# A change to a kernel

A Trainium2 kernel in raw Bass. Each change is traced through the code before it is run; then its result is given, and at the end why.

## The inputs

From the reference program:

~~~python
kernel_name = 'mk_flamingo_gated_d1_seqx_r2_9a1a53'
~~~

The reference program's inputs, by name, type and shape:

~~~text
x: float32 [8, 512, 512]
ctx_1024: float32 [8, 512, 512]
g_xattn: float32 [1]
g_ffn: float32 [1]
L0_xattn_w_sim: float32 [1536]
L0_xattn_b_sim: float32 [1]
L0_xattn_W_qv: float32 [2048, 512]
L0_xattn_b_qv: float32 [512]
L0_ffn_Wq: float32 [512, 512]
L0_ffn_Wk: float32 [512, 512]
L0_ffn_Ws: float32 [512, 40]
L0_ffn_Wd: float32 [512, 40]
L0_ffn_Wv: float32 [5, 512, 64]
L0_ffn_Wo: float32 [5, 64, 512]
~~~

## The kernel

This version passes the check below. Parts that the changes do not touch are left out, as marked.

~~~python
from contextlib import ExitStack
import concourse.bass as bass
from concourse import mybir
F32 = mybir.dt.float32
F32R = mybir.dt.float32r
I32 = mybir.dt.int32
BF16 = mybir.dt.bfloat16
ALU = mybir.AluOpType
ACT = mybir.ActivationFunctionType
AX_X = mybir.AxisListType.X
P = 128
EPS = 1e-5
PASSES = ((0, 0), (0, 1), (1, 0))
def mean_rstd(dve, part, stats, size, mean, work, rstd, done, count):
# ... lines 15 to 21 left out
    elif part == 1:
        written(2)
        dve.tensor_scalar(mean, both[:, 0], 0.5, None, ALU.mult).then_inc(done, 1)
        dve.tensor_scalar(var, both[:, 1], 1.0 / size, EPS, ALU.mult, ALU.add).then_inc(done, 1)
        dve.tensor_tensor(diff, diff, diff, ALU.mult).then_inc(done, 1)
    elif part == 2:
        written(5)
        dve.scalar_tensor_tensor(var, diff, 0.25, var, ALU.mult, ALU.add).then_inc(done, 1)
    elif part == 3:
        written(6)
        dve.tensor_scalar(guess.bitcast(I32), var.bitcast(I32), 1, None, ALU.logical_shift_right).then_inc(done, 1)
    elif part == 4:
        written(7)
        dve.tensor_scalar(rstd.bitcast(I32), guess.bitcast(I32), -1.0, float(0x5F3759DF), ALU.mult,
                          ALU.add).then_inc(done, 1)
    else:
        written(part + 3)
        if part % 3 == 2:
            dve.tensor_tensor(guess, rstd, rstd, ALU.mult).then_inc(done, 1)
        elif part % 3 == 0:
            dve.scalar_tensor_tensor(guess, guess, -0.5, var, ALU.mult, ALU.mult).then_inc(done, 1)
        else:
            dve.scalar_tensor_tensor(rstd, guess, 1.5, rstd, ALU.add, ALU.mult).then_inc(done, 1)
ROOT_PARTS = 14
ROOT_STEPS = 17
def cross_attention(nc, x, ctx, ctx_t, g_xattn, w_sim, w_sim_cols, b_sim, w_qv, b_qv, x1, x1_norm, x1_stats, stage, spare,
                    ahead):
    B, T, D = x.shape
    NT, ND = T // P, D // P
    assert NT == ND == 4
    with ExitStack() as mem:
        def sb(name, shape, dt=F32):
# ... lines 54 to 58 left out
        w1_row = sb("w1_row", [P, D])
# ... lines 60 to 62 left out
        gate = sb("gate", [P, 1])
        gate_raw = sb("gate_raw", [P, 1])
        bias_row = sb("bias_row", [P, D])
        we_raw, wc_raw = spare[:, 0], spare[:, 1]
        wh = sb("wh", [P, 2, ND, D], F32R)
        weh = sb("weh", [P, 2, ND, D], F32R)
        wec = sb("wec", [P, 2, ND, D], F32R)
        x_sb = sb("x_sb", [P, NT, D])
# ... lines 71 to 74 left out
        c_t2 = sb("c_t2", [P, 2, ND, T], F32R)
        c_2 = sb("c_2", [P, 2, NT, D], F32R)
        a_sb = sb("a_sb", [P, 2, T])
        junk = a_sb
        h_t2 = sb("h_t2", [P, 2, ND, T], F32R)
        eh_t2 = sb("eh_t2", [P, 2, ND, T], F32R)
        tmp = sb("tmp", [P, ND, T])
# ... lines 82 to 91 left out
        rden = sb("rden", [P, NT])
# ... lines 93 to 114 left out
        gate_ready = sem("gate_ready")
        bias_ready = sem("bias_ready")
# ... lines 117 to 123 left out
        ct_hi = sem("ct_hi")
        ct_lo = sem("ct_lo")
# ... lines 126 to 128 left out
        newton = sem("newton")
# ... lines 130 to 133 left out
        ew1_ready = sem("ew1_ready")
        ew1_biased = sem("ew1_biased")
# ... lines 136 to 145 left out
        rden_ready = sem("rden_ready")
        a_ready = sem("a_ready")
# ... lines 148 to 154 left out
        eh_hi = sem("eh_hi")
        eh_lo = sem("eh_lo")
# ... lines 157 to 173 left out
        def cast_hi(act, pair, k, operand):
            return act.activation(pair[:, 0, k, :], operand[:, k, :], ACT.Copy)
        def take_lo(eng, pair, k, operand):
            return eng.tensor_tensor(pair[:, 1, k, :], operand[:, k, :], pair[:, 0, k, :].bitcast(F32), ALU.subtract)
        def stage_loaded(eng, b, t, use):
            eng.wait_ge(slot_loaded[t], b * (3 * 16) + use * 16 - 16)
        def first_x_loaded(eng, t):
            eng.wait_ge(slot_loaded[t], 16)
        def ctx_source(eng, b, t, first):
            if first:
                eng.wait_ge(c0_loaded[t], 16)
                return weh_raw
            stage_loaded(eng, b, t, 2)
            return stage
        def ctx_t_source(eng, b, k, first):
            if first:
                eng.wait_ge(ct0_loaded[k], 16)
                return x_sb
            stage_loaded(eng, b, k, 1)
            return stage
        e_sb = stage
        wh_raw, weh_raw = we_raw, wc_raw
        block = mem.enter_context(nc.Block())
        @block.sync
        def _(sp):
            def load_x(b, first=False, second=False):
                for t in range(NT):
                    if second:
                        sp.wait_ge(et_ps, t + 1)
                        sp.wait_ge(ew1_ready, t + 1)
                    elif not first:
                        sp.wait_ge(c_lo, b * NT - NT + t + 1)
                    sp.dma_start(stage[:, t, :], of(x_dram, b)[:, t, :]).then_inc(slot_loaded[t], 16)
            def load_ctx_t(b):
                for k in range(ND):
                    sp.wait_ge(et_ps, b * NT + k + 1)
                    sp.wait_ge(ew1_ready, b * NT + k + 1)
                    sp.dma_start(stage[:, k, :], of(ct_dram, b)[:, k, :]).then_inc(slot_loaded[k], 16)
            def load_ctx(b):
                for t in range(NT):
                    sp.wait_ge(ct_lo, b * ND + t + 1)
                    sp.dma_start(stage[:, t, :], of(c_dram, b)[:, t, :]).then_inc(slot_loaded[t], 16)
            def load_first_ctx_t():
                for k in range(ND):
                    sp.dma_start(x_sb[:, k, :], of(ct_dram, 0)[:, k, :]).then_inc(ct0_loaded[k], 16)
            def load_first_ctx():
                for t in range(NT):
                    sp.dma_start(weh_raw[:, t, :], of(c_dram, 0)[:, t, :]).then_inc(c0_loaded[t], 16)
            def load_residual(b):
                sp.dma_start(x_sb[:], of(x_dram, b)).then_inc(res_loaded, 16)
            def store(b, t):
                sp.wait_ge(x1_ready, b * NT + t + 1)
                sp.dma_start(of(x1_dram, b)[:, t, :], x_sb[:, t, :]).then_inc(x1_stored, 16)
            def next_loads(b, more):
                load_ctx_t(b + 1)
                load_ctx(b + 1)
                for t in range(NT - 2):
                    store(b, t)
                if more:
                    load_x(b + 2)
                for t in range(NT - 2, NT):
                    store(b, t)
                sp.wait_ge(x1_stored, (b + 1) * NT * 16)
                sp.wait_ge(x1_stats_done, (b + 1) * NT)
                load_residual(b + 1)
            load_x(0, True)
            sp.dma_start(w_cols[:], w_sim_cols).then_inc(cols_loaded, 16)
            load_first_ctx_t()
            sp.dma_start(w1_row[:], w_sim[0:D].partition_broadcast(P)).then_inc(dots_loaded, 16)
            sp.dma_start(bsim_col[:], b_sim.partition_broadcast(P)).then_inc(dots_loaded, 16)
            load_first_ctx()
            sp.dma_start(gate_raw[:], g_xattn.partition_broadcast(P)).then_inc(bias_loaded, 16)
            sp.dma_start(bias_row[:], b_qv.partition_broadcast(P)).then_inc(bias_loaded, 16)
            sp.dma_start(wh_raw[:], w_blocks[1]).then_inc(wh_loaded, 16)
            load_x(1, second=True)
            sp.wait_ge(ct_lo, ND)
            load_residual(0)
            sp.wait_ge(c_lo, NT)
            sp.dma_start(weh_raw[:], w_blocks[2]).then_inc(weh_loaded, 16)
            sp.wait_ge(w_lo, ND)
            sp.dma_start(we_raw[:], w_blocks[0]).then_inc(wraw_loaded, 16)
            sp.wait_ge(w_lo, 2 * ND)
            sp.dma_start(wc_raw[:], w_blocks[3]).then_inc(wraw_loaded, 16)
            with sp.Fori(0, B - 2) as b:
                next_loads(b, True)
            next_loads(B - 2, False)
            sp.wait_ge(c_lo, B * NT)
            sp.dma_start(stage[:], of(x1_dram, 0)).then_inc(ahead_loaded, 16)
            sp.wait_ge(wec_ready, B * ND)
            for buffer, weight in zip((we_raw, wc_raw), ahead):
                sp.dma_start(buffer[:, :, 0:weight.shape[1]], weight.rearrange("(k p) n -> p k n", p=P)).then_inc(ahead_loaded, 16)
            for t in range(NT):
                store(B - 1, t)
            sp.wait_ge(x1_stored, B * NT * 16)
            sp.wait_ge(ahead_loaded, 3 * 16)
        @block.gpsimd
        def _(pool):
            pool.memset(ident[:], 0.0).then_inc(ident_ready, 1)
            pool.memset(ones[:], 1.0).then_inc(ident_ready, 1)
            pool.wait_ge(ident_ready, 2)
            pool.affine_select(out=ident[:], in_=ident[:], compare_op=ALU.not_equal, fill=1.0, base=0,
                               pattern=[[-1, P]], channel_multiplier=1).then_inc(ident_ready, 1)
            def ctx_lo(b, first=False):
# ... lines 277 to 294 stand in the diff
                if t == 0:
# ... lines 296 to 313 stand in the diff
            return ps_s[:, 0, :].rearrange("p (k t) -> p k t", k=ND) if t % 2 else ps_t[:]
        @block.scalar
        def _(act):
            def copy_e(b, t):
                act.wait_ge(et_ps, b * NT + t + 1)
                act.activation(e_t[:, :, t * P:(t + 1) * P], turned_e(t), ACT.Copy).then_inc(et_copied, 1)
            def ctx_t_hi(b, k, first):
                cast_hi(act, c_t2, k, ctx_t_source(act, b, k, first)).then_inc(ct_hi, 1)
            def scaled_e_hi(b, k):
                act.wait_ge(es_ready, b * ND + k + 1)
                act.activation(es_t2[:, 0, k, :], tmp[:, k, :], ACT.Copy).then_inc(es_hi, 1)
            def ctx_hi(b, first):
                for t in range(NT):
                    cast_hi(act, c_2, t, ctx_source(act, b, t, first)).then_inc(c_hi, 1)
            def weights_hi(pair, raw, loaded, tiles):
                act.wait_ge(loaded, 16)
                for k in tiles:
                    cast_hi(act, pair, k, raw).then_inc(w_hi, 1)
            def rows_hi(b, tiles):
                for k in tiles:
                    act.activation(e_t2[:, 0, k, :], e_t[:, k, :], ACT.Copy).then_inc(et_hi, 1)
            def softmax_exp(b, t):
                act.wait_ge(nmax_ready, b * NT + t + 1)
                if t >= 2:
                    act.wait_ge(at_ps, b * NT + t - 1)
                act.activation(a_sb[:, t % 2, :], ps_s[:, t % 2, :], ACT.Exp, bias=nmax[:, t:t + 1],
                               accum_out=den[:, t:t + 1]).then_inc(a_exp, 1)
# ... lines 341 to 357 stand in the diff
            def softmax(b):
                for t in range(NT + 1):
                    if t < NT:
                        softmax_exp(b, t)
                    if t:
                        probs_hi(b, t - 1)
            def attended(b, first, more):
                if not first:
                    act.wait_ge(feat_ps, b * NT)
                    rows_hi(b, range(ND))
                for k in range(ND):
                    act.wait_ge(ht_ps, b * ND + k + 1)
                    act.activation(h_t2[:, 0, k, :], ps_h[:, k % 2, :], ACT.Copy).then_inc(ht_hi, 1)
                    if k == 0:
                        act.wait_ge(b_dve, b * 6 + 4)
                        act.activation(bexp[:], mtot[:], ACT.Exp, bias=ngmax[:, 0:1],
                                       accum_out=bsum[:, 0:1]).then_inc(bexp_ready, 1)
                    act.wait_ge(eh_ready, b * ND + k + 1)
                    act.activation(eh_t2[:, 0, k, :], tmp[:, k, :], ACT.Copy).then_inc(eh_hi, 1)
                for k in range(ND):
                    act.wait_ge(wec_ready, b * ND + k + 1)
                    act.activation(wec[:, 0, k, :], tmp[:, k, :], ACT.Copy).then_inc(wec_hi, 1)
                    if more and k in (1, 2):
                        if k == 1:
                            act.wait_ge(hc_ready, b * ND + ND)
                            act.wait_ge(et_lo, b * ND + ND)
                        copy_e(b + 1, k - 1)
            def front(b):
                for t in range(2, NT):
                    copy_e(b, t)
                for k in range(ND):
                    ctx_t_hi(b, k, False)
                    scaled_e_hi(b, k)
                ctx_hi(b, False)
            def first_front():
                for k in range(ND):
                    ctx_t_hi(0, k, True)
                for t in range(NT):
                    copy_e(0, t)
                for k in range(ND):
# ... lines 398 to 403 stand in the diff
            attended(0, True, True)
            with act.Fori(0, B - 2) as b:
                front(b + 1)
                softmax(b + 1)
                attended(b + 1, False, True)
            front(B - 1)
            softmax(B - 1)
            attended(B - 1, False, False)
        @block.vector
        def _(dve):
            def row_stats(b, t, first=False):
                if first:
                    first_x_loaded(dve, t)
                else:
                    stage_loaded(dve, b, t, 0)
                dve.bn_stats(stats[:, t, :], stage[:, t, :]).then_inc(stats_done, 1)
            def root(b, part):
                if part == 0:
                    dve.wait_ge(stats_done, b * NT + NT)
                mean_rstd(dve, part, stats[:], D, mean[:], work[:], rstd[:], newton, b * ROOT_STEPS)
            def normalise_x(b, t):
                if t == 0:
                    dve.wait_ge(newton, b * ROOT_STEPS + ROOT_STEPS)
                dve.tensor_scalar(e_sb[:, t, :], e_sb[:, t, :], mean[:, t:t + 1], rstd[:, t:t + 1],
                                  ALU.subtract, ALU.mult).then_inc(e_ready, 1)
            def row_dot(b, t):
                dve.wait_ge(e_ready, b * NT + t + 1)
                if t >= 2:
                    dve.wait_ge(ew1_ready, b * NT + t - 1)
# ... lines 433 to 441 stand in the diff
                dve.tensor_scalar(tmp[:, k, :], e_t[:, k, :], w3_col[:, k:k + 1], w2_col[:, k:k + 1],
                                  ALU.mult, ALU.add).then_inc(es_ready, 1)
# ... lines 444 to 452 stand in the diff
                if not first:
                    row_dots(b)
                dve.wait_ge(et_copied, b * NT + NT)
                if first:
                    dve.wait_ge(cols_loaded, 16)
                scaled_e(b, 0, first)
                for k in range(ND):
# ... lines 460 to 472 stand in the diff
            def row_max(b, t):
# ... lines 474 to 482 stand in the diff
            def probs_lo(b, t):
                dve.wait_ge(at_hi, b * NT + t + 1)
                dve.tensor_tensor(a_t2[:, 1, :, t * P:(t + 1) * P], ps_t[:],
                                  a_t2[:, 0, :, t * P:(t + 1) * P].bitcast(F32), ALU.subtract).then_inc(at_lo, 1)
            def row_totals(b):
                dve.wait_ge(nmax_ready, b * NT + NT)
                dve.wait_ge(ew1_biased, b + 1)
                dve.scalar_tensor_tensor(mtot[:], nmax[:], -1.0, ew1[:], ALU.mult, ALU.add).then_inc(b_dve, 1)
            def row_totals_max(b):
# ... lines 492 to 518 stand in the diff
                root_after = {2: range(7), 3: range(7, ROOT_PARTS)}
                row_max(b, 0)
                row_max(b, 1)
                for t in range(NT):
                    normalise(b, t)
                    if 2 <= t + 1 < NT:
                        row_max(b, t + 1)
                    if t == NT - 1:
                        row_totals(b)
                    if more:
                        for t_next in stats_after.get(t, ()):
                            row_stats(b + 1, t_next)
                        for part in root_after.get(t, ()):
                            root(b + 1, part)
                    probs_lo(b, t)
                    if t == 0:
                        residual(b - 1, 2)
                    if t == 1:
                        x1_row_stats(b - 1, 2)
                row_totals_max(b)
            def row_share(b, k):
                dve.tensor_tensor_reduce(out=junk[:, k % 2, :], in0=e_t[:, k, :], in1=ps_b[:], scale=1.0, scalar=0.0,
                                         op0=ALU.mult, op1=ALU.add, accum_out=hc[:, k:k + 1]).then_inc(hc_ready, 1)
            def attended(b, first, more):
                dve.wait_ge(b_pe, b * 4 + 1)
                dve.tensor_reduce(gmax[:], ps_b[0:1, 0:P], AX_X, ALU.max, negate=True).then_inc(b_dve, 1)
                if not first:
                    residual(b - 1, NT - 1)
                    x1_row_stats(b - 1, NT - 1)
                for k in range(ND):
                    if k == 0:
                        dve.wait_ge(b_pe, b * 4 + 2)
                        dve.tensor_copy(ngmax[:], ps_b[:, 0:1]).then_inc(b_dve, 1)
                    elif k == 1:
                        dve.wait_ge(b_pe, b * 4 + 3)
                        dve.reciprocal(rtot[:], ps_b[:, 0:1]).then_inc(b_dve, 1)
                        dve.wait_ge(b_dve, b * 6 + 5)
                        dve.tensor_scalar(batt[:], bexp[:], rtot[:, 0:1], None, ALU.mult).then_inc(b_dve, 1)
                    dve.wait_ge(ht_hi, b * ND + k + 1)
                    dve.tensor_tensor(h_t2[:, 1, k, :], ps_h[:, k % 2, :], h_t2[:, 0, k, :].bitcast(F32),
                                      ALU.subtract).then_inc(ht_lo, 1)
                    dve.tensor_tensor(tmp[:, k, :], ps_h[:, k % 2, :], e_t[:, k, :], ALU.mult).then_inc(eh_ready, 1)
                    if more and k < ND - 1:
                        normalise_x(b + 1, k)
                    if k == ND - 2:
                        dve.wait_ge(b_pe, b * 4 + 4)
                        row_share(b, 0)
                for k in range(1, ND):
                    if k >= 2:
                        dve.wait_ge(hc_ready, b * ND + k - 1)
                    row_share(b, k)
                if more:
                    normalise_x(b + 1, ND - 1)
                dve.wait_ge(wraw_loaded, 2 * 16)
                for k in range(ND + 1):
                    if k < ND:
                        dve.wait_ge(hc_ready, b * ND + k + 1)
                        dve.wait_ge(eh_lo, b * ND + k + 1)
                        dve.scalar_tensor_tensor(tmp[:, k, :], wc_raw[:, k, :], hc[:, k:k + 1], we_raw[:, k, :],
                                                 ALU.mult, ALU.add).then_inc(wec_ready, 1)
                    if k:
                        dve.wait_ge(wec_hi, b * ND + k)
                        take_lo(dve, wec, k - 1, tmp).then_inc(wec_lo, 1)
                if not first:
                    keep_stats(b - 1)
                    dve.wait_ge(all_stats_done, b)
            def residual(b, t):
                dve.wait_ge(xb_ready, b * NT + t + 1)
                dve.wait_ge(feat_ps, b * NT + t + 1)
                dve.scalar_tensor_tensor(x_sb[:, t, :], ps_f[:, t % 2, :], gate[:, 0:1], x_sb[:, t, :],
                                         ALU.mult, ALU.add).then_inc(x1_ready, 1)
            def x1_row_stats(b, t):
                dve.wait_ge(x1_ready, b * NT + t + 1)
                dve.bn_stats(x1_stats[:, t, :], x_sb[:, t, :]).then_inc(x1_stats_done, 1)
            def keep_stats(b):
                dve.wait_ge(x1_stats_done, b * NT + NT)
                dve.tensor_scalar(all_stats[:, bass.ds(b * NT, NT), :], x1_stats[:], 1.0, None,
                                  ALU.mult).then_inc(all_stats_done, 1)
            for t in range(NT):
                row_stats(0, t, True)
            for part in range(ROOT_PARTS):
# ... lines 600 to 611 stand in the diff
                front(b + 1, False)
                softmax(b + 1, True)
                attended(b + 1, False, True)
            front(B - 1, False)
            softmax(B - 1, False)
            attended(B - 1, False, False)
            before = slice(0, (B - 1) * NT)
            for part in range(ROOT_PARTS):
                mean_rstd(dve, part, all_stats[:], D, all_mean[:], all_work[:], x1_norm[:, 0, before], x1_newton, 0)
            dve.wait_ge(x1_newton, ROOT_STEPS)
            dve.scalar_tensor_tensor(x1_norm[:, 1, before], all_mean[:], -1.0, x1_norm[:, 0, before], ALU.mult,
                                     ALU.mult).then_inc(x1_newton, 1)
            for t in range(NT):
                residual(B - 1, t)
                x1_row_stats(B - 1, t)
            dve.wait_ge(x1_newton, ROOT_STEPS + 1)
            dve.wait_ge(x1_stats_done, B * NT)
        @block.tensor
        def _(pe):
            pe.wait_ge(ident_ready, 3)
            def product(out, left, right, start, stop, ready=None):
                n = 0
                for k in range(ND):
                    if ready:
                        ready(k)
                    for l, r in PASSES:
                        n += 1
                        last = pe.matmul(out, left(l, k), right(r, k), start=start and n == 1,
                                         stop=stop and n == ND * len(PASSES))
                return last
            def turn_e(b, t):
                pe.wait_ge(e_ready, b * NT + t + 1)
                if t >= 2:
                    pe.wait_ge(et_copied, b * NT + t - 1)
                for k in range(ND):
                    last = pe.transpose(turned_e(t)[:, k, :], e_sb[:, t, k * P:(k + 1) * P], ident[:])
                last.then_inc(et_ps, 1)
            def scores(b, t):
                def ready(k):
                    pe.wait_ge(es_lo, b * ND + k + 1)
                    pe.wait_ge(ct_lo, b * ND + k + 1)
                if t >= 2:
                    pe.wait_ge(a_exp, b * NT + t - 1)
                product(ps_s[:, t % 2, :], lambda l, k: es_t2[:, l, k, t * P:(t + 1) * P],
                        lambda r, k: c_t2[:, r, k, :], True, True, ready if t == 0 else None).then_inc(s_ready, 1)
            def turn_a(b, t):
                pe.wait_ge(a_ready, b * NT + t + 1)
                if t == 0:
                    pe.wait_ge(et_copied, b * NT + NT)
                else:
                    pe.wait_ge(at_lo, b * NT + t)
                for k in range(NT):
                    last = pe.transpose(ps_t[:, k, :], a_sb[:, t % 2, k * P:(k + 1) * P], ident[:])
                last.then_inc(at_ps, 1)
            def attend(b, k):
                if k == 0:
                    pe.wait_ge(at_lo, b * NT + NT)
                    pe.wait_ge(c_lo, b * NT + NT)
                if k >= 2:
                    pe.wait_ge(eh_ready, b * ND + k - 1)
                product(ps_h[:, k % 2, :], lambda l, j: c_2[:, l, j, k * P:(k + 1) * P],
                        lambda r, j: a_t2[:, r, j, :], True, True).then_inc(ht_ps, 1)
            def row_weights(b, step):
                if step == 0:
                    pe.wait_ge(b_dve, b * 6 + 2)
                    pe.transpose(ps_b[0:1, 0:P], pmax[:], ident[:]).then_inc(b_pe, 1)
                elif step == 1:
                    pe.wait_ge(b_dve, b * 6 + 3)
                    pe.matmul(ps_b[:, 0:1], ones[0:1, :], gmax[:], start=True, stop=True).then_inc(b_pe, 1)
                elif step == 2:
                    pe.wait_ge(bexp_ready, b + 1)
                    pe.matmul(ps_b[:, 0:1], ones[:], bsum[:], start=True, stop=True).then_inc(b_pe, 1)
                else:
                    pe.wait_ge(b_dve, b * 6 + 6)
# ... lines 686 to 689 left out
            def feats(b, t, part):
                out = ps_f[:, t % 2, :]
                cols = slice(t * P, (t + 1) * P)
                if part == 0:
# ... lines 694 to 696 left out
                    product(out, lambda l, k: h_t2[:, l, k, cols], lambda r, k: wh[:, r, k, :], True, False,
                            lambda k: pe.wait_ge(ht_lo, b * ND + k + 1))
                elif part == 1:
                    pe.wait_ge(w_lo, 2 * ND)
                    product(out, lambda l, k: eh_t2[:, l, k, cols], lambda r, k: weh[:, r, k, :], False, False,
                            lambda k: pe.wait_ge(eh_lo, b * ND + k + 1))
# ... lines 703 to 732 left out
            with pe.Fori(0, B - 1) as b:
# ... lines 734 to 738 left out
def expert_attention(nc, x1, x1_norm, x1_stats, stage, spare, g_ffn, wk, wo, out):
    B, T, D = x1.shape
    NT, ND = T // P, D // P
    H, DH = 8, 64
# ... lines 743 to 798 left out
    ORDER = [what[:2] for n in range(CUT, CUT + STEPS) for what in parts_at(n) + parts_at(n - STEPS) if what[2] == 0]
# ... lines 800 to 803 left out
    with ExitStack() as mem:
        def sb(name, shape, dt=F32):
# ... lines 806 to 809 left out
        gate = sb("gate_2", [P, 1])
# ... lines 811 to 838 left out
        rden = sb("rden_2", [P, H, NT])
# ... lines 840 to 845 left out
        gate_ready = sem("gate_ready")
# ... lines 847 to 882 left out
        rden_ready = sem("rden_ready")
# ... lines 884 to 925 left out
        def _(sp):
            def load_x1(b):
                sp.dma_start(stage[:], of(x1_dram, b)).then_inc(x1_loaded, 16)
# ... lines 929 to 952 left out
            with sp.Fori(0, B - 2) as b:
# ... lines 954 to 958 left out
        def _(pool):
# ... lines 960 to 968 left out
            def mix_values(b, p, first=False):
# ... lines 970 to 977 left out
                for e in range(E):
                    pool.tensor_tensor(v_tmp[:] if e else acc, xv[:, :, e, :].unsqueeze(2).broadcast_to(shape),
                                       pick[:, 0, e, :, 2 * p:2 * p + 2].unsqueeze(3).broadcast_to(shape),
                                       ALU.mult).then_inc(v_steps, 1)
# ... lines 982 to 993 left out
            def rest(b, first=False):
                for p in range(1, PAIRS):
                    mix_values(b, p, first)
                for p in range(LAST_PAIR - 1):
                    mix_sums(b, p)
            mix_values(0, 0, True)
            rest(0, True)
            with pool.Fori(0, B - 1) as b:
                mix_sums(b, LAST_PAIR - 1)
                mix_values(b + 1, 0)
                rest(b + 1)
            mix_sums(B - 1, LAST_PAIR - 1)
        @block.scalar
        def _(act):
            def take_weights(name):
                for k in range(weights[name].shape[2]):
                    if name not in LOADED:
                        act.wait_ge(w_loaded[name][k], 16)
                    act.activation(weight_tile(name, 0, k), passing(name, k), ACT.Copy).then_inc(w_hi[name], 1)
            def normalise(b, tiles, first):
                act.wait_ge(norm_ready, b + 1)
                if not first:
                    act.wait_ge(x1_loaded, b * 16)
                for t in tiles:
                    act.activation(stage[:, t, :], stage[:, t, :], ACT.Identity, bias=norm[:, 1, t:t + 1],
                                   scale=norm[:, 0, t:t + 1]).then_inc(y_act, 1)
# ... lines 1020 to 1026 left out
            def probs_copy(b, n, first):
# ... lines 1028 to 1031 left out
                act.activation(pt[:, h % 4, :, t * P:(t + 1) * P],
                               ps_s[:, n % BANKS, :].rearrange("p (k t) -> p k t", k=NT), ACT.Copy).then_inc(pt_ready, 1)
            def out_copy(b, p, first):
# ... lines 1035 to 1037 left out
                act.activation(o_t[:], ps_o[:], ACT.Copy).then_inc(o_ready, 1)
            def part_hi(b, name, n, first):
                ps = ps_r[:, bank_of((name, n)), :]
                if name == "turn_y":
# ... lines 1042 to 1044 left out
                    act.activation(y_t2[:, 0, :, n * P:(n + 1) * P], ps.rearrange("p (k t) -> p k t", k=ND),
                                   ACT.Copy).then_inc(yt_hi, 1)
                elif name == "experts":
# ... lines 1048 to 1051 left out
                    act.activation(logits[:, :, :, n * H:(n + 1) * H],
                                   ps[:, NV:NX].rearrange("p (s h e) -> p s e h", s=2, h=H),
                                   ACT.Copy).then_inc(logits_ready, 1)
                    act.activation(xv[:, n], ps[:, 0:NV].rearrange("p (e k) -> p e k", e=E),
                                   ACT.Copy).then_inc(xv_ready, 1)
                elif name == "q":
                    act.wait_ge(q_ps, b * PAIRS + n + 1)
                    act.activation(q2[:, n % 2, 0, :], ps, ACT.Copy, scale=SCALE).then_inc(q_hi, 1)
                elif name == "k":
                    act.wait_ge(k_ps, b * PAIRS + n + 1)
                    act.activation(k2[:, n % 2, 0, :], ps, ACT.Copy).then_inc(k_hi, 1)
                elif name == "turn_z":
                    act.wait_ge(zt_ps, b * KZ + n + 1)
                    act.activation(z_t2[:, 0, n, :], ps, ACT.Copy).then_inc(zt_hi, 1)
            def step(b, n, part, first=False):
                if part == 0:
# ... lines 1068 to 1070 left out
                    if n % 2 == 0:
                        for before in (n - 2, n - 1):
                            if 0 <= before < STEPS:
                                probs_copy(b, before, first)
# ... lines 1075 to 1080 left out
                if n in NORMALISE_TILES:
                    normalise(b, NORMALISE_TILES[n], first)
                if n == GATES_AT:
                    act.wait_ge(logits_ready, b * NT + NT)
                    act.activation(sig[:], logits[:, 0], ACT.Exp, scale=-1.0).then_inc(sig_exp, 1)
            for n in range(EARLY - STEPS, EARLY):
# ... lines 1087 to 1091 left out
                if n == 0:
                    act.wait_ge(gate_loaded, 16)
                    act.activation(gate[:], gate_raw[:], ACT.Tanh).then_inc(gate_ready, 1)
            with act.Fori(0, B - 1) as b:
# ... lines 1096 to 1103 left out
        def _(dve):
            def last_norm(part):
                last = slice((B - 1) * NT, B * NT)
                if part < ROOT_PARTS:
                    mean_rstd(dve, part, x1_stats[:], D, last_mean[:], last_work[:], x1_norm[:, 0, last], last_newton, 0)
                else:
                    dve.wait_ge(last_newton, ROOT_STEPS)
                    dve.scalar_tensor_tensor(x1_norm[:, 1, last], last_mean[:], -1.0, x1_norm[:, 0, last], ALU.mult,
                                             ALU.mult).then_inc(last_newton, 1)
            def take_norm(b, first):
                if not first:
                    dve.wait_ge(last_newton, ROOT_STEPS + 1)
                    dve.wait_ge(y_act, b * NT)
                dve.tensor_scalar(norm[:], x1_norm[:, :, bass.ds(b * NT, NT)], 1.0, None, ALU.mult).then_inc(norm_ready, 1)
            def row_max(b, n):
                dve.wait_ge(s_ready, b * STEPS + n + 1)
                dve.tensor_reduce(nmax[:, n:n + 1], ps_s[:, n % BANKS, :], AX_X, ALU.max, negate=True).then_inc(nmax_ready, 1)
            def row_maxima(b, n):
                if n % 2 == 0:
                    row_max(b, n)
                    row_max(b, n + 1)
            def mix_product(b, h):
# ... lines 1126 to 1134 left out
                dve.tensor_tensor(out, ps[:, :, a, :].unsqueeze(2).broadcast_to(shape),
                                  coef[:, h].unsqueeze(3).broadcast_to(shape), ALU.mult).then_inc(z_dve, 1)
# ... lines 1137 to 1144 left out
            def row_sums(b, p):
                dve.wait_ge(p_exp, b * STEPS + PAIR * p + PAIR)
                heads = slice(2 * p, 2 * p + 2)
                dve.reciprocal(rden[:, heads, :], den[:, heads, :]).then_inc(rden_ready, 1)
            def coefficients(b, p):
                heads = slice(2 * p, 2 * p + 2)
                dve.wait_ge(rden_ready, b * PAIRS + p + 1)
                if p == 0:
                    dve.wait_ge(mask_ready, b + 1)
                dve.tensor_tensor(coef[:, heads], pick[:, 1, :, :, heads].rearrange("p e t h -> p h t e"),
                                  rden[:, heads, :].unsqueeze(3).broadcast_to([P, 2, NT, E]),
                                  ALU.mult).then_inc(coef_ready, 1)
            def part_lo(b, name, n):
# ... lines 1158 to 1163 left out
                elif name == "q":
                    dve.wait_ge(q_hi, b * PAIRS + n + 1)
                    dve.scalar_tensor_tensor(q2[:, n % 2, 1, :], ps, SCALE, q2[:, n % 2, 0, :].bitcast(F32), ALU.mult,
                                             ALU.subtract).then_inc(q_lo, 1)
                elif name == "k":
# ... lines 1169 to 1171 left out
                elif name == "turn_z":
# ... lines 1173 to 1175 left out
                elif name == "result":
                    if n == 0:
                        dve.wait_ge(xres_loaded, b * 16 + 16)
                        dve.wait_ge(gate_ready, 1)
                    dve.wait_ge(res_ps, b * NT + n + 1)
                    dve.scalar_tensor_tensor(x_res[:, n, :], ps, gate[:, 0:1], x_res[:, n, :],
                                             ALU.mult, ALU.add).then_inc(out_ready, 1)
# ... lines 1183 to 1202 left out
            def invert(b):
                dve.wait_ge(gates, b * GATES + 4)
                dve.reciprocal(sig[:], sig[:]).then_inc(gates, 1)
            def route_values(b, first):
# ... lines 1207 to 1209 left out
                dve.scalar_tensor_tensor(pick[:, 0].rearrange("p e t h -> p e (t h)"), logits[:, 0], 1.5, sig[:],
                                         ALU.is_lt, ALU.mult).then_inc(pick_ready, 1)
# ... lines 1212 to 1215 left out
            def step(b, n, part, first=False):
# ... lines 1217 to 1225 left out
                if part == 3:
# ... lines 1227 to 1231 left out
                    if n == GATES_AT + 4:
                        invert(b)
# ... lines 1234 to 1249 left out
            for n in range(EARLY - STEPS, EARLY):
# ... lines 1251 to 1257 left out
                if 0 <= n <= ROOT_PARTS:
                    last_norm(n)
            with dve.Fori(0, B - 1) as b:
# ... lines 1261 to 1271 left out
        def _(pe):
            pe.wait_ge(ident_ready, 1)
            def wait_read(b, what):
# ... lines 1275 to 1277 left out
                elif name == "experts":
                    pe.wait_ge(logits_ready, b * NT + n + 1)
                    pe.wait_ge(xv_ready, b * NT + n + 1)
                elif name == "q":
                    pe.wait_ge(q_lo, b * PAIRS + n + 1)
                elif name == "k":
                    pe.wait_ge(k_lo, b * PAIRS + n + 1)
                elif name == "turn_o":
                    pe.wait_ge(z_dve, b * H + 2 * n + 2)
                elif name == "turn_z":
# ... lines 1288 to 1290 left out
            def wait_bank(b, what, first, last):
                place = ORDER.index(what) - RING
                while True:
                    before = ORDER[place]
                    offset = (before in AHEAD) - (what in AHEAD) - (place < 0)
                    if not (first and offset < 0) and not (last and offset > 0):
                        wait_read(b + offset, before)
# ... lines 1298 to 1303 left out
            def shared_part(b, name, n, part, parts, first, last):
# ... lines 1305 to 1307 left out
                if name == "turn_y":
                    pe.wait_ge(y_act, b * NT + n + 1)
                    for k in range(ND):
                        end = pe.transpose(ps[:, k * P:(k + 1) * P], stage[:, n, k * P:(k + 1) * P], ident[:])
                    end.then_inc(yt_ps, 1)
                elif name in "qk":
# ... lines 1314 to 1325 left out
                elif name == "experts":
# ... lines 1327 to 1337 left out
                elif name == "turn_o":
# ... lines 1339 to 1342 left out
                elif name == "turn_z":
# ... lines 1344 to 1388 left out
            def step(b, n, part, first=False, last=False):
                if part == 0 and 0 <= n < STEPS and n % 2 == 0:
                    scores(b, n, first)
                if part == 1 and n % 2 == 0:
                    for before in (n - 2, n - 1):
                        if 0 <= before < STEPS:
                            turn_probs(b, before)
# ... lines 1396 to 1404 left out
            with pe.Fori(0, B - 1) as b:
# ... lines 1406 to 1412 left out
def program(nc, x, ctx, ctx_t, g_xattn, g_ffn, w_sim, w_sim_cols, b_sim, w_qv, b_qv, wq, wk, w_vsd, wo, x1, out):
    B, T, D = x.shape
    with ExitStack() as mem:
        x1_norm, x1_stats, stage, spare = (
            mem.enter_context(nc.sbuf_tensor(name, shape, F32)) for name, shape in (
                ("x1_norm", [P, 2, B * T // P]), ("x1_stats", [P, T // P, 6]), ("stage", [P, T // P, D]),
                ("spare", [P, 2, D // P, D])))
        cross_attention(nc, x, ctx, ctx_t, g_xattn, w_sim, w_sim_cols, b_sim, w_qv, b_qv, x1, x1_norm, x1_stats, stage, spare,
                        (w_vsd, wq))
        expert_attention(nc, x1, x1_norm, x1_stats, stage, spare, g_ffn, wk, wo, out)
def kernel(x, ctx_1024, g_xattn, g_ffn, L0_xattn_w_sim, L0_xattn_b_sim, L0_xattn_W_qv, L0_xattn_b_qv,
# ... lines 1424 to 1429 left out
    D = x.shape[2]
# ... lines 1431 to 1458 left out
~~~

## The check

Each version is built for the chip and then run in the instruction-level simulator with its race detector on. The run must end, and the outputs must be finite and agree with the reference within bounds. A version can fail by a data race, a semaphore race, a deadlock, NaN or inf, wrong values, a read of memory that it has not written, or a refusal by the build. The simulator fills memory that was never written with NaN and refuses most reads of bytes that still belong to an earlier tile. The race detector takes semaphore waits and drains, with what follows from them, as order. Queue order serves between TensorE's matmuls and transposes, except in the row-tile case below; on another engine it does not order a compute instruction's write after an earlier compute instruction's read, whatever the distance. It also counts as data races, when nothing orders them, two engines on one PSUM bank and 32-partition quadrant, reads included; two matmuls from different row tiles of one tiling mode into one bank and quadrant; and two Pool instructions in which different Q7 cores both read or both write the same 16 partitions, the cores being counted from each operand's start partition. A wait on an engine's compute instruction covers its earlier compute instructions. Most reads of SBUF or PSUM bytes last written under another tensor's name are refused, padding included.

## Change 1, to the kernel above

~~~diff
--- before.py
+++ after.py
@@ -277,18 +277,20 @@
                 for t in range(NT):
                     pool.wait_ge(c_hi, b * NT + t + 1)
                     take_lo(pool, c_2, t, weh_raw if first else stage).then_inc(c_lo, 1)
-            def weight_lo(pair, raw, before):
-                for k in range(ND):
+            def weight_lo(pair, raw, before, tiles):
+                for k in tiles:
                     pool.wait_ge(w_hi, before + k + 1)
                     take_lo(pool, pair, k, raw).then_inc(w_lo, 1)
             def rows_lo(b):
                 for k in range(ND):
                     pool.wait_ge(et_hi, b * ND + k + 1)
                     take_lo(pool, e_t2, k, e_t).then_inc(et_lo, 1)
+            def scaled_lo(b, k):
+                pool.wait_ge(eh_hi, b * ND + k + 1)
+                take_lo(pool, eh_t2, k, tmp).then_inc(eh_lo, 1)
             def rest(b):
                 for k in range(ND):
-                    pool.wait_ge(eh_hi, b * ND + k + 1)
-                    take_lo(pool, eh_t2, k, tmp).then_inc(eh_lo, 1)
+                    scaled_lo(b, k)
                     if k:
                         add_bias(b, k - 1)
             def add_bias(b, t):
@@ -296,18 +298,26 @@
                     pool.wait_ge(bias_ready, 1)
                     pool.wait_ge(res_loaded, b * 16 + 16)
                 pool.tensor_tensor(x_sb[:, t, :], x_sb[:, t, :], bias_row[:], ALU.add).then_inc(xb_ready, 1)
+            pool.wait_ge(ew1_biased, 1)
+            ctx_lo(0, True)
+            weight_lo(wh, wh_raw, 0, (0, 1))
+            pool.wait_ge(newton, 2 * ROOT_STEPS)
+            weight_lo(wh, wh_raw, 0, (2, 3))
+            weight_lo(weh, weh_raw, ND, range(ND))
             for k in range(ND):
-                pool.wait_ge(ct_hi, k + 1)
-                take_lo(pool, c_t2, k, x_sb).then_inc(ct_lo, 1)
-            ctx_lo(0, True)
-            weight_lo(wh, wh_raw, 0)
+                scaled_lo(0, k)
             rows_lo(0)
-            weight_lo(weh, weh_raw, ND)
-            with pool.Fori(0, B - 1) as b:
-                rest(b)
-                ctx_lo(b + 1)
-                add_bias(b, NT - 1)
-                rows_lo(b + 1)
+            add_bias(0, 0)
+            add_bias(0, 1)
+            add_bias(0, 2)
+            ctx_lo(1)
+            add_bias(0, NT - 1)
+            rows_lo(1)
+            with pool.Fori(0, B - 2) as b:
+                rest(b + 1)
+                ctx_lo(b + 2)
+                add_bias(b + 1, NT - 1)
+                rows_lo(b + 2)
             rest(B - 1)
             add_bias(B - 1, NT - 1)
         def turned_e(t):
@@ -341,17 +351,24 @@
             def probs_hi(b, t):
                 act.wait_ge(at_ps, b * NT + t + 1)
                 act.activation(a_t2[:, 0, :, t * P:(t + 1) * P], ps_t[:], ACT.Copy).then_inc(at_hi, 1)
+            def normalise(b, t):
+                act.wait_ge(rden_ready, b * NT + t + 1)
+                act.activation(a_sb[:, t % 2, :], a_sb[:, t % 2, :], ACT.Copy, scale=rden[:, t:t + 1]).then_inc(a_ready, 1)
             def first_softmax():
                 softmax_exp(0, 0)
+                normalise(0, 0)
                 weights_hi(wh, wh_raw, wh_loaded, (0, 1))
+                probs_hi(0, 0)
                 softmax_exp(0, 1)
-                probs_hi(0, 0)
+                normalise(0, 1)
                 weights_hi(wh, wh_raw, wh_loaded, (2, 3))
+                probs_hi(0, 1)
                 softmax_exp(0, 2)
-                probs_hi(0, 1)
+                normalise(0, 2)
                 rows_hi(0, (0, 1))
+                probs_hi(0, 2)
                 softmax_exp(0, 3)
-                probs_hi(0, 2)
+                normalise(0, 3)
                 rows_hi(0, (2, 3))
                 probs_hi(0, 3)
                 weights_hi(weh, weh_raw, weh_loaded, range(ND))
@@ -398,6 +415,8 @@
                     scaled_e_hi(0, k)
                 act.wait_ge(bias_loaded, 2 * 16)
                 act.activation(gate[:], gate_raw[:], ACT.Tanh).then_inc(gate_ready, 1)
+                act.wait_ge(gate_ready, 1)
+                act.activation(bias_row[:], bias_row[:], ACT.Copy, scale=gate[:, 0:1]).then_inc(bias_ready, 1)
                 ctx_hi(0, True)
             first_front()
             first_softmax()
@@ -433,9 +452,9 @@
                 dve.tensor_tensor_reduce(out=junk[:, t % 2, :], in0=e_sb[:, t, :], in1=w1_row[:], scale=1.0,
                                          scalar=0.0, op0=ALU.mult, op1=ALU.add,
                                          accum_out=ew1[:, t:t + 1]).then_inc(ew1_ready, 1)
-            def ctx_t_lo(b, k):
+            def ctx_t_lo(b, k, first):
                 dve.wait_ge(ct_hi, b * ND + k + 1)
-                take_lo(dve, c_t2, k, stage).then_inc(ct_lo, 1)
+                take_lo(dve, c_t2, k, x_sb if first else stage).then_inc(ct_lo, 1)
             def scaled_e(b, k, first):
                 if not first:
                     dve.wait_ge(wec_lo, b * ND - ND + k + 1)
@@ -444,9 +463,11 @@
             def scaled_e_lo(b, k):
                 dve.wait_ge(es_hi, b * ND + k + 1)
                 take_lo(dve, es_t2, k, tmp).then_inc(es_lo, 1)
-            def row_dots(b, begin=0):
-                for t in range(begin, NT):
+            def row_dots(b):
+                for t in range(NT):
                     row_dot(b, t)
+                bias_dots(b)
+            def bias_dots(b):
                 dve.wait_ge(ew1_ready, b * NT + NT)
                 dve.tensor_scalar(ew1[:], ew1[:], bsim_col[:, 0:1], None, ALU.add).then_inc(ew1_biased, 1)
             def front(b, first):
@@ -460,13 +481,13 @@
                     if k + 1 < ND:
                         scaled_e(b, k + 1, first)
                     if not first:
-                        ctx_t_lo(b, k)
+                        ctx_t_lo(b, k, False)
+                    elif k < 2:
+                        ctx_t_lo(b, k + 2, True)
                     scaled_e_lo(b, k)
                     if k == 0 and not first:
                         residual(b - 1, 0)
-                if first:
-                    row_dots(b, 2)
-                else:
+                if not first:
                     residual(b - 1, 1)
                     x1_row_stats(b - 1, 0)
                     x1_row_stats(b - 1, 1)
@@ -474,9 +495,11 @@
                 dve.wait_ge(s_ready, b * NT + t + 1)
                 dve.tensor_reduce(nmax[:, t:t + 1], ps_s[:, t % 2, :], AX_X, ALU.max, negate=True).then_inc(
                     nmax_ready, 1)
-            def normalise(b, t):
+            def invert(b, t):
                 dve.wait_ge(a_exp, b * NT + t + 1)
                 dve.reciprocal(rden[:, t:t + 1], den[:, t:t + 1]).then_inc(rden_ready, 1)
+            def normalise(b, t):
+                invert(b, t)
                 dve.wait_ge(rden_ready, b * NT + t + 1)
                 dve.tensor_scalar(a_sb[:, t % 2, :], a_sb[:, t % 2, :], rden[:, t:t + 1], None,
                                   ALU.mult).then_inc(a_ready, 1)
@@ -492,27 +515,32 @@
                 dve.wait_ge(b_dve, b * 6 + 1)
                 dve.reduce_max(pmax[:], mtot[:], AX_X).then_inc(b_dve, 1)
             def first_softmax():
+                row_dot(0, 0)
                 row_max(0, 0)
+                row_dot(0, 1)
+                invert(0, 0)
+                row_dot(0, 2)
+                row_dot(0, 3)
+                bias_dots(0)
+                row_max(0, 1)
+                probs_lo(0, 0)
+                invert(0, 1)
                 row_stats(1, 0)
-                normalise(0, 0)
-                row_max(0, 1)
+                row_max(0, 2)
                 row_stats(1, 1)
-                probs_lo(0, 0)
-                normalise(0, 1)
+                probs_lo(0, 1)
+                invert(0, 2)
                 row_stats(1, 2)
+                row_max(0, 3)
                 row_stats(1, 3)
-                row_max(0, 2)
-                probs_lo(0, 1)
-                normalise(0, 2)
-                for part in range(4):
+                probs_lo(0, 2)
+                invert(0, 3)
+                row_totals(0)
+                for part in range(5):
                     root(1, part)
-                row_max(0, 3)
-                probs_lo(0, 2)
-                normalise(0, 3)
-                row_totals(0)
                 probs_lo(0, 3)
                 row_totals_max(0)
-                for part in range(4, ROOT_PARTS):
+                for part in range(5, ROOT_PARTS):
                     root(1, part)
             def softmax(b, more):
                 stats_after = {0: (0, 1), 1: (2, 3)}
@@ -600,12 +628,10 @@
                 root(0, part)
             for t in range(NT):
                 normalise_x(0, t)
+            for k in range(2):
+                ctx_t_lo(0, k, True)
+            front(0, True)
             dve.wait_ge(dots_loaded, 2 * 16)
-            for t in range(2):
-                row_dot(0, t)
-            front(0, True)
-            dve.wait_ge(gate_ready, 1)
-            dve.tensor_scalar(bias_row[:], bias_row[:], gate[:, 0:1], None, ALU.mult).then_inc(bias_ready, 1)
             first_softmax()
             attended(0, True, True)
             with dve.Fori(0, B - 2) as b:
~~~

### Trace

1. Hunks in order.
- Pool: `weight_lo` takes `tiles`; new `scaled_lo` (eh_hi, eh_lo, tmp, eh_t2); `rest` uses it.
- Pool main: the c_t2 low parts (ct_hi, ct_lo, x_sb) leave. New are `wait_ge(ew1_biased, 1)` and `wait_ge(newton, 2 * ROOT_STEPS)`. Batch 0 is unrolled with `scaled_lo(0, k)` before `rows_lo(0)`, and the loop runs B - 2 trips with shifted indices.
- ScalarE: new `normalise` (rden_ready, a_sb, rden, a_ready); `first_softmax` interleaves it.
- ScalarE first front: the bias_row scaling by gate (gate_ready, bias_ready) arrives from VectorE.
- VectorE: `ctx_t_lo` gains `first`, reading x_sb; `row_dots` is split, with `bias_dots`; `front` issues ctx_t_lo for tiles 2 and 3 and drops its row dots; `invert` is split from `normalise`.
- VectorE `first_softmax`: all four `row_dot(0, t)` now stand among the row maxima, and the normalising there becomes `invert` only. Main: ctx_t_lo 0 and 1 come before `front`, and the dots_loaded wait comes after it.

2. Pool, c_t2 low parts moved. VectorE issues k = 0, 1 before `front`, then k + 2 at k = 0, 1 inside it, so ct_lo reaches 4 in tile order. Each waits `ct_hi, b * ND + k + 1`. ScalarE issues those casts first in `first_front`, needing only ct0_loaded. `scores` waits `ct_lo, b * ND + k + 1`, so c_t2 is complete per k. `load_residual(0)` overwrites x_sb after `ct_lo >= ND`; the increments come from the reading instructions, and each reader waited for the ScalarE read. That move is ordered.

3. Can the new Pool waits hang? ew1_biased reaches 1 after `bias_dots(0)`, which needs the four row dots and, before them, `row_max(0, 0)` and `invert(0, 0)`. These need s_ready 1 (es_lo and ct_lo, now both VectorE) and a_exp 1. ScalarE reaches exp 0 after `ctx_hi(0, True)`, which needs c0_loaded; the sync queue issues those loads without waits. No Pool work lies on this path.

4. newton >= 34 comes from `root(1, ...)`. It needs stage loaded with x of batch 1, which waits et_ps and ew1_ready, and `probs_lo(0, 3)`, which waits at_hi 4. ScalarE's path to at_hi 4 uses wh tiles and e_t rows and no Pool result. `weight_lo` on wh then gives w_lo 4, weh tiles give 8. The weh load waits c_lo 4, issued by Pool earlier. No cycle shows here.

5. Pool order `scaled_lo(0, k)` before `rows_lo(0)`: could TensorE want et_lo before eh exists? `feats` opens the group with h (`True, False`), then eh (`False, False`); the closing part stands in lines left out. ScalarE waits et_lo 4 only inside the wec loop, after eh_lo 4 has been given, and Pool reaches `rows_lo(0)` next. The printed lines leave no cycle. Loop shift: trip b handles batch b + 1; first trip `rest(1)`, `ctx_lo(2)`, last trip b = B - 3 gives `rest(B - 2)`, `ctx_lo(B - 1)`, `rows_lo(B - 1)`; then `rest(B - 1)`. Each batch appears once.

6. bias_row on ScalarE: it waits bias_loaded 32, then gate_ready 1 before reading gate as scale, so the same-engine read is covered. Pool waits `bias_ready, 1`. VectorE's removed gate_ready wait is replaced in `residual` by xb_ready, which follows Pool's wait on the later ScalarE instruction. Ordered.

7. VectorE's `dots_loaded` wait now follows `front(0, True)`. The w1_row and bsim_col reads are in `row_dot` and `bias_dots`, both later. A scaled_e read uses w3_col and w2_col after cols_loaded. Fine.

8. Now the moved row dots: what do they write? `out=junk[:, t % 2, :]`, with `junk = a_sb`. So dot 0 and dot 2 write a_sb half 0, dots 1 and 3 half 1 ([128, 512] F32 each). Formerly all four preceded the first row maximum and so the first exp. Trace the new VectorE order: `row_dot(0, 0)` writes half 0; `row_max(0, 0)` increments nmax_ready to 1; exp 0 on ScalarE waits for that, and so lies after dot 0. Half 0 now holds live exponentials.

9. `row_dot(0, 1)` writes half 1. Half 1's exp waits nmax_ready 2, given by `row_max(0, 1)`, which stands after dot 3. Dots 1 and 3 are therefore before exp 1, and dot 3 waits ew1_ready 2, which covers dot 1. Half 1 closes.

10. Half 0: `invert(0, 0)` waits a_exp 1 and raises rden_ready to 1. Next is `row_dot(0, 2)`, which waits `e_ready` 3 and `ew1_ready` 1, and writes a_sb half 0. Meanwhile ScalarE `normalise(0, 0)` waits only rden_ready 1, then reads and writes a_sb half 0 in place. Then `turn_a(0, 0)` on TensorE waits a_ready 1 and transposes half 0.

11. Does any line order dot 2 against these? For dot 2 first, ScalarE would have to wait ew1_ready 3 or something later; rden_ready 1 precedes dot 2 in VectorE order. For dot 2 last, VectorE would need a wait that follows them, such as one on at_ps (or at_hi; a_ready for the normalising alone), before it; its first at_hi wait is in `probs_lo(0, 0)`, after `row_max(0, 1)`. Dot 2's waits are on VectorE's own counters, with a_exp 1 from the invert. a_exp 1 orders exp 0, not the normalising after it. Engines run independently and order each other only by semaphores, as the Trainium skill's architecture page states; nothing closes this pair.

12. Could `row_dot` use another buffer in batch 0? The `out=` operand is an unchanged line in the diff, and `junk = a_sb` is printed and untouched. `tensor_tensor_reduce` writes its elementwise product there, so the probability row would also be overwritten by products.

13. Remaining: ScalarE exp 2 waits at_ps 1 and nmax_ready 3, so it lies after dot 2 and the transpose. PSUM: ps_t is read by probs_hi, then by probs_lo after at_hi; `turn_a(0, 1)` waits at_lo 1. No further collision shows.

14. Weighing: the unordered accesses to a_sb half 0 by `row_dot(0, 2)` on VectorE and by `normalise(0, 0)` on ScalarE (also the TensorE transpose) exist on every schedule, and are reached with no earlier hang. Wrong probabilities for the first row tile would be the later consequence. The forecast is that the race detector stops at this pair.

Verdict before the run: it fails with a data race (chance of passing: 3 in 100).

### Result

The version failed with a data race.

~~~text
RaceCondition: Single-core race (core 0)
READ(a_sb) without proper synchronization with prior op WRITE(a_sb) which is DVE instruction #44, but this READ is only synchronized with DVE instructions through #43.
Prior Instruction I-800 : DVE TENSOR_TENSOR_REDUCE wait:S[ew1_ready]>=1 out=[dt.float32@a_sb_set:[[1024, 128], [1, 512]], dt.float32@ew1_set+2:[[4, 128], [1, 1]]] in=[dt.float32@stage_set+1024:[[2048, 128], [1, 512]], dt.float32@w1_row_set:[[512, 128], [1, 512]], 0, 1] isa_opcode=174 verify=True op_name=TENSOR_TENSOR_REDUCE rd1_en=True subdim=0 shape=CustomDveShape.TTSS imm2=0.0 row=1 perf_max=0 stateful=False 
Current Instruction I-456 : ACT Activation wait:S[rden_ready]>=1 out=[dt.float32@a_sb_set:[[1024, 128], [1, 512]]] in=[dt.float32@a_sb_set:[[1024, 128], [1, 512]], 0, dt.float32@rden_set:[[4, 128], [1, 1]], 0] func=ActivationFunctionType.Copy  update:S[a_ready]++1
~~~

## Trying a fix

Steps 10 and 11 found it. I-800, VectorE instruction #44, waiting `ew1_ready` >= 1, is `row_dot(0, 2)`; I-456 is ScalarE's `normalise(0, 0)`, whose `rden_ready` >= 1 covers VectorE only through #43, `invert(0, 0)`. Dot 2 must precede `row_max(0, 0)`, keeping the tile order that `ew1_ready` counts.

~~~diff
--- before.py
+++ after.py
@@ -517,8 +517,8 @@
             def first_softmax():
                 row_dot(0, 0)
+                row_dot(0, 1)
+                row_dot(0, 2)
                 row_max(0, 0)
-                row_dot(0, 1)
                 invert(0, 0)
-                row_dot(0, 2)
                 row_dot(0, 3)
                 bias_dots(0)
~~~

Exp 0 waits `nmax_ready` 1, which now covers both dots into half 0. Dot 3 stays in half 1, after dot 1 and before `row_max(0, 1)`, hence before exp 1. Tile order is kept, so the sync engine's `ew1_ready` counts still name the right stage tiles. The moved dots need only `e_ready` and earlier dots, so no wait cycle arises. The remaining risk is a second fault elsewhere in this wide change, partly in lines left out. Chance of passing: 86 in 100.

The patched version passed the check.

The run confirms that dots 0 to 2 before `row_max(0, 0)` close the race in the simulator; the patched version was not run on a chip. This cures the fault and keeps the tile order. It gives up the overlap of dots 1 and 2 with the first softmax; dot 3 and `bias_dots(0)` stay interleaved. The cause's "must precede" is too strong: `dve.wait_ge(at_ps, 1)` before dot 2 would also order the pair.

## Why change 1 failed

The deciding rule is in the message and in the Trainium skill's architecture overview: engines run in parallel unless a semaphore orders them, and unsynchronised access to one memory is a real hazard. Before the change all four dots preceded `row_max(0, 0)`, so the first exponential came after every scratch write of those dots. A chip could get the dot's elementwise products in place of probabilities.

The trace in hindsight. The forecast was right. Step 11 decided it, by looking for a wait in both directions.

Step 3's "No Pool work lies on this path" is false: the transposes need `pe.wait_ge(ident_ready, 3)`, which Pool supplies, though before its new wait. Step 4's "no Pool result" is false for the same reason: `at_hi` 4 needs `at_ps` 4, from transposes that read `ident`. Step 3's "before them" holds only for dots 2 and 3: dot 0 precedes `row_max(0, 0)`, and dots 0 and 1 precede `invert(0, 0)`. Step 5's "after eh_lo 4 has been given" is false: the `et_lo` wait at k = 1 follows `wec_ready` 2, which guarantees `eh_lo` 2; parts 3 and 4 need only `eh_hi`, already issued by ScalarE, so no hang results.

Step 5 also rested on left-out `feats` lines. The patched version, which keeps the Pool order, settles the doubts of steps 3 to 5 about hangs, for the simulator.

To carry over. When work that borrows a buffer as scratch is moved, list its discarded outputs too, and check that a semaphore chain orders each such write, before or after, against every other engine's reads and writes of the same bytes.
